# A change to a kernel

A Trainium2 kernel in raw Bass. Each change is traced through the code before it is run; then its result is given, and at the end why.

## The inputs

From the reference program:

~~~python
kernel_name = 'mk_seq_postln_d1_jaxref_r8_814f01'
~~~

The reference program's inputs, by name, type and shape:

~~~text
L0_attn_x: float32 [16, 512, 128]
L0_attn_Wq: float32 [128, 1024]
L0_attn_Wk: float32 [128, 1024]
L0_attn_Wv: float32 [128, 1024]
L0_attn_Wg: float32 [128, 1024]
L0_attn_Wo: float32 [1024, 128]
L0_ffn_lin0_w: float32 [128, 128]
L0_ffn_lin0_b: float32 [128]
L0_ffn_swi1_w1: float32 [128, 128]
L0_ffn_swi1_b1: float32 [128]
L0_ffn_swi1_w2: float32 [128, 128]
L0_ffn_swi1_b2: float32 [128]
L0_ffn_gate_w: float32 [8, 128]
L0_ffn_exp_w1: float32 [8, 128, 128]
L0_ffn_exp_w3: float32 [8, 128, 128]
L0_ffn_exp_w2: float32 [8, 128, 128]
L0_ffn_sh_w1: float32 [128, 256]
L0_ffn_sh_w3: float32 [128, 256]
L0_ffn_sh_w2: float32 [256, 128]
L0_ffn_lin1_w: float32 [128, 128]
L0_ffn_lin1_b: float32 [128]
L0_ffn_swi2_w1: float32 [128, 128]
L0_ffn_swi2_b1: float32 [128]
L0_ffn_swi2_w2: float32 [128, 128]
L0_ffn_swi2_b2: float32 [128]
~~~

## The kernel

This version passes the check below. Parts that the changes do not touch are left out, as marked.

~~~python
import concourse.bass as bass
from concourse import mybir
from contextlib import ExitStack
def gated_linear_attention_and_moe_block(
    nc: bass.Bass,
    x: bass.AP,
    Wq: bass.AP,
    Wk: bass.AP,
    Wv: bass.AP,
    Wg: bass.AP,
    Wo: bass.AP,
    lin0_w: bass.AP,
# ... lines 13 to 31 left out
):
# ... lines 33 to 35 left out
    i32 = mybir.dt.int32
    ALU = mybir.AluOpType
    ACT = mybir.ActivationFunctionType
    AX = mybir.AxisListType
    B, T, D = x.shape
    H = Wq.shape[1] // D
    C = 128
    NC = T // C
    HP = 2
    NP = H // HP
    G = HP * NC
    W = HP * T
    E, _, FH = exp_w1.shape
    NS = sh_w1.shape[1] // FH
    NE = E + NS
# ... lines 51 to 59 stand in the diff
            return ctx.enter_context(nc.sbuf_tensor(name, shape, dt))
        def sem(name):
            return ctx.enter_context(nc.semaphore(name))
        banks = [ctx.enter_context(nc.psum_tensor(f"bank{n}", [128, 512], fp32)) for n in range(8)]
        wq, wk, wg, wvo = ([sb(f"{n}_{part}", [128, H * D], f32r) for part in ("hi", "lo")]
                           for n in ("wq", "wk", "wg", "wvo"))
        ew1, ew3 = ([sb(f"{n}_{part}", [128, NE * FH], f32r) for part in ("hi", "lo")] for n in ("ew1", "ew3"))
        swf = [sb(f"swf_{part}", [128, 2 * 2 * D], f32r) for part in ("hi", "lo")]
        ew2 = [sb(f"ew2_{part}", [128, NE * D], f32r) for part in ("hi", "lo")]
        ew_raw = sb("ew_raw", [128, 3, NE * FH])
        ew1_raw, ew3_raw, ew2_raw = (ew_raw[:, i, :] for i in range(3))
        PARTS = 3
        spread = sb("spread", [PARTS * E, E, 128], bf16)
        eye_bf = sb("eye_bf", [128, 128], bf16)
        gate_rows = sb("gate_rows", [E, D])
        gate_t = sb("gate_t", [128, C])
        lin_b = sb("lin_b", [128, 2])
        swi_b = sb("swi_b", [128, 4])
        swf_b = sb("swf_b", [128, 4])
# ... lines 79 to 86 stand in the diff
        x_nat = sb("x_nat", [128, NC, D])
        xT = [sb(f"xT_{part}", [128, T], f32r) for part in ("hi", "lo")]
        qq_sb = [sb(f"qq_sb{i}", [128, 2, W]) for i in range(2)]
        q_sb = [t[:, 0, :] for t in qq_sb]
        qd_sb = [t[:, 1, :] for t in qq_sb]
        e_sb = sb("e_sb", [128, W // 2])
        k_sb = [sb(f"k_sb{i}", [128, W]) for i in range(2)]
# ... lines 94 to 99 stand in the diff
        sq_lo = sb("sq_lo", [128, 2 * HP, T], bf16)
        kt_sb = sb("kt_sb", [128, HP, NC - 1, 128])
        s_sb = sb("s_sb", [128, HP, NC - 1, D])
        ss_sb = sb("ss_sb", [128, 16])
        rn_sb = [sb(f"rn_sb{i}", [128, 2, HP, NC]) for i in range(2)]
        raw = {"wq": q_sb[0], "wk": q_sb[1], "wg": k_sb[0]}
        wv_raw = k_sb[1]
        wvT = a_sb[1]
        linT = tot_sb[1]
        wo = qd_sb[0][:, :].rearrange("p (h d) -> p h d", h=H)
        lin = qd_sb[1][:, 0:2 * D].rearrange("p (i d) -> p i d", i=2)
        swi = qd_sb[1][:, 2 * D:6 * D].rearrange("p (i n) -> p i n", i=2)
# ... lines 112 to 118 left out
        xt_sb = [[w[:, i * T:(i + 1) * T] for w in wg] for i in range(2)]
        r_sb = [w[:, 0:T] for w in wvo]
        xt32 = k_sb[1][:, 0:T]
# ... lines 122 to 124 left out
        comb_t = sb("comb_t", [PARTS * E, T], bf16)
# ... lines 126 to 128 left out
        gt, eq, eqe = (qd_sb[0][:, n * NC * E * E:(n + 1) * NC * E * E].rearrange("p (t j) -> p t j", j=E) for n in range(3))
# ... lines 130 to 133 left out
        gc_part = [[(wq, wk)[i // 2][part][:, i % 2 * T:(i % 2 + 1) * T] for i in range(4)] for part in range(2)]
        gc = [v_sb[i // 2][:, i % 2 * HP:(i % 2 + 1) * HP, :].rearrange("p c d -> p (c d)") for i in range(4)]
        sg = [sq_sb[:, i, :] for i in range(2)]
        gu = [t[:, :, :, :].rearrange("p h c d -> p (h c d)")[:, 0:T] for t in (kt_sb, s_sb)]
        s2, h_sb = (q_sb[0][:, i * T:(i + 1) * T] for i in range(2))
        s1 = q_sb[1][:, 0:T]
        o_sb = [k_sb[0][:, i * T:(i + 1) * T].rearrange("p (c d) -> p c d", c=NC) for i in range(2)]
        fold_ps = [banks[6], banks[7]]
        pj = [banks[0], banks[1]]
        sc = [banks[2], banks[3]]
# ... lines 144 to 159 left out
        const_dve = sem("const_dve")
# ... lines 161 to 178 left out
        rb_full = sem("rb_full")
        qn_done = sem("qn_done")
        q1_done = sem("q1_done")
        e_done = sem("e_done")
        k_up = sem("k_up")
        q_up = sem("q_up")
        tot_pool = sem("tot_pool")
        tot_done = sem("tot_done")
# ... lines 187 to 192 stand in the diff
        s_done = sem("s_done")
        av_done = sem("av_done")
        res_done = sem("res_done")
        ln_chain = sem("ln_chain")
        ve_done = sem("ve_done")
        rstd_done = sem("rstd_done")
        x1_done = sem("x1_done")
        out_done = [sem(f"out_done{i}") for i in range(2)]
# ... lines 201 to 235 left out
        def await_count(eng, s, count):
            if not (isinstance(count, int) and count <= 0):
                eng.wait_ge(s, count)
        def halves(ap, m):
            return ap.rearrange("p (n two m) -> p n two m", two=2, m=m)
# ... lines 241 to 245 left out
        def block_product(eng, ops, par, P, n):
# ... lines 247 to 249 left out
            else:
                before, count = (tot_pool, P * 2 + n) if n <= 2 else (tot_done, P * 5 + n - 2)
                eng.wait_ge(before, count)
            src = tot(par, m).rearrange("p (n two) -> p n two", two=2)
            ops.tensor_tensor(tot(par, 2 * m), src[:, :, 0], src[:, :, 1], ALU.mult).then_inc(tot_pool if n < 2 else tot_done, 1)
        def even_odd(ap):
            v = ap.rearrange("p (n k i) -> p n k i", k=2, i=2)
            return v[:, :, 0, :], v[:, :, 1, :]
# ... lines 258 to 265 stand in the diff
        @block.sync
        def _(sp):
            sp.dma_start(x_nat[:, :, :], x[0].rearrange("(c t) d -> t c d", t=C)).then_inc(xn_in, 16)
            for name, w in (("wq", Wq), ("wk", Wk), ("wg", Wg)):
                sp.dma_start(raw[name][:, :], w).then_inc(raw_in[name], 16)
            sp.dma_start(wv_raw[:, :], Wv).then_inc(w_in, 16)
            sp.dma_start(wo[:, :, :], Wo.rearrange("(h v) d -> v h d", v=D)).then_inc(w_in, 16)
            sp.dma_start(lin[:, 0, :], lin0_w).then_inc(w_in, 16)
# ... lines 274 to 283 left out
            sp.dma_start(x_all[:, :, :], x.rearrange("b (c t) d -> t (b c) d", t=C)).then_inc(x_in, 16)
            for dst, routed, shared in ((ew1_raw, exp_w1, sh_w1), (ew3_raw, exp_w3, sh_w3)):
                sp.dma_start(dst[:, 0:E * FH].rearrange("p (e f) -> p e f", e=E), routed.rearrange("e d f -> d e f")).then_inc(x_in, 16)
                sp.dma_start(dst[:, E * FH:NE * FH], shared).then_inc(x_in, 16)
# ... lines 288 to 290 left out
            def next_x(b):
                sp.wait_ge(xt_full, b)
                sp.dma_start(x_nat[:, :, :], x[bass.ds(b, 1)].rearrange("a (c t) d -> t (a c) d", t=C)).then_inc(xn_in, 16)
# ... lines 294 to 305 left out
            def store(n, par):
                sp.wait_ge(x1_done, B + n + 1)
                sp.dma_start(out[bass.ds(n, 1)].rearrange("a (c t) d -> t (a c) d", t=C), o_sb[par][:, :, :]).then_inc(out_done[par], 16)
# ... lines 309 to 319 left out
        def pool_setup(pool):
            nc.gpsimd.memset(ident[:, :], 0.0).then_inc(ident_done, 1)
            pool.wait_ge(ident_done, 1)
            nc.gpsimd.affine_select(out=ident[:, :], in_=ident[:, :], compare_op=ALU.not_equal, fill=1.0,
                                    base=0, pattern=[[-1, 128]], channel_multiplier=1).then_inc(ident_done, 1)
            nc.gpsimd.memset(ones[:, :], 1.0).then_inc(const_pool, 1)
            nc.gpsimd.memset(ones_wide[:, :], 1.0).then_inc(const_pool, 1)
            nc.gpsimd.memset(mask_half[:, :, :], 1.0).then_inc(const_pool, 1)
# ... lines 328 to 334 left out
            for i, m in enumerate((2, 4, 8, 16)):
                view = mask_half[:, i, :].rearrange("p (n m) -> p n m", m=m)
# ... lines 337 to 339 left out
                pool.wait_ge(const_pool, 12 + i)
                nc.gpsimd.affine_select(out=spread[:, :, :], in_=spread[:, :, :], compare_op=ALU.not_equal, fill=1.0,
                                        base=-i * E, pattern=[[-1, E], [0, 128]], channel_multiplier=1).then_inc(const_pool, 1)
            for i, m in enumerate((2, 4, 8, 16)):
                view = mask_half[:, i, :].rearrange("p (n m) -> p n m", m=m)
                nc.gpsimd.affine_select(out=view, in_=view, compare_op=ALU.is_ge, fill=0.0,
                                        base=m - 1, pattern=[[2 * m, 64 // m], [0, m]], channel_multiplier=-1).then_inc(const_pool, 1)
        CONST_POOL = 19
# ... lines 348 to 353 stand in the diff
                    pool.wait_ge(sq_full, P * 4 + n + 1)
                    pool.wait_ge(sq_top, P * 4 + n + 1)
                    nc.gpsimd.tensor_tensor(sq_lo[:, n, :], sq_sb[:, n % 2, :], sq_hi[:, n, :], ALU.subtract).then_inc(sq_done, 1)
                def inverse_norms(i):
                    pool.wait_ge(ss_evac, P * 2 + i + 1)
                    nc.gpsimd.tensor_tensor(rn_sb[par][:, i, :, :].rearrange("p h c -> p (h c)"), ss_sb[:, i * G:(i + 1) * G],
                                            expo[:, 0:G], ALU.pow).then_inc(rn_done, 1)
                for n in range(2 * HP - 1):
# ... lines 362 to 364 left out
                await_count(pool, q1_done, (P - 1) * 3)
# ... lines 366 to 401 left out
        def _(pe):
            def transposes_of_x(n):
                pe.wait_ge(xn_in, (n + 1) * 16)
                await_count(pe, qn_done, n * NP * HP - 1)
                for c in range(NC):
                    mm = nc.tensor.transpose(nb_ps[:, c * C:(c + 1) * C], x_nat[:, c, :], ident[:, :])
                mm.then_inc(xt_full, 1)
# ... lines 409 to 415 left out
            def project(p, P, w, n):
                bank = bank_of(P, n)
                col = (p * HP + n % HP) * D
                if n < HP:
                    three_passes(bank[:, :].rearrange("p (n k i) -> p n k i", k=2, i=2), lambda i: w[i][:, col:col + D],
                                 lambda i: xT[i][:, :].rearrange("p (n i k) -> p n k i", k=2, i=2)).then_inc(pj_full, 1)
                else:
                    three_passes(bank[:, :], lambda i: w[i][:, col:col + D], lambda i: xT[i][:, :]).then_inc(pj_full, 1)
            def project_values(p, P, n):
                bank = bank_of(P, 6 + n)
                for i in range(2):
                    c = 2 * n + i
                    mm = three_passes(bank[:, i * HP * D:(i + 1) * HP * D], lambda k: xT[k][:, c * C:(c + 1) * C],
                                      lambda k: wvo[k][:, p * HP * D:(p + 1) * HP * D])
                mm.then_inc(pj_full, 1)
            def sums_of_squares(P, i, n_x):
# ... lines 432 to 438 left out
                for h in range(HP):
                    for c in range(NC):
                        col = (h * NC + c) * SS
                        for part, sq in enumerate((sq_hi, sq_lo)):
                            mm = nc.tensor.matmul((nb_ps, su_ps)[i][:, col:col + SS], sq[:, i * HP + h, c * C:(c + 1) * C],
                                                  ones[:, :], start=part == 0, stop=part == 1)
                mm.then_inc(ss_full, 1)
            def spread_norms(par, P):
                pe.wait_ge(rn_done, P * 2 + 1)
                await_count(pe, s_done, (P - 1) * HP * (NC - 1))
                for h, bank in enumerate((nb_ps, kt_ps)):
                    for c in range(NC):
                        mm = nc.tensor.transpose(bank[:, c * C:(c + 1) * C],
# ... lines 452 to 491 stand in the diff
                    pe.wait_ge(k_up, (P + 1) * 6)
                    if not last:
                        pe.wait_ge(qn_done, (P + 2) * HP)
                else:
                    pe.wait_ge(kt_evac, P * HP + 1)
                for c in range(NC - 1):
                    lo = h * T + c * C
                    mm = nc.tensor.transpose(kt_ps[:, c * C:(c + 1) * C], k_sb[par][:, lo:lo + C], ident[:, :])
                mm.then_inc(kt_full, 1)
            def state_updates(par, P, h):
                pe.wait_ge(kt_evac, P * HP + h + 1)
                pe.wait_ge(pj_evac, (P + 1) * 8)
                if h == 0:
                    await_count(pe, s_done, P * HP * (NC - 1))
                    pe.wait_ge(ss_evac, 2 * (P + 1))
                for c in range(NC - 1):
                    mm = nc.tensor.matmul((su_ps, kt_ps)[h][:, c * D:(c + 1) * D], kt_sb[:, h, c, :],
                                          v_sb[par][:, c, h * D:(h + 1) * D], start=True, stop=True)
# ... lines 510 to 516 stand in the diff
                    await_count(pe, res_done, b)
                for c in range(NC):
                    nc.tensor.matmul(y_ps[:, c * D:(c + 1) * D], at_sb[par][:, h * NC + c, :], v_sb[par][:, c, h * D:(h + 1) * D],
                                     start=p == 0 and h == 0 and c == 0, stop=False, skip_group_check=True)
            def outputs_of_state(p, P, h):
                par = p % 2
                pe.wait_ge(s_done, (P + 1) * HP * (NC - 1))
                pe.wait_ge(q_up, (P + 1) * 6)
                for c in range(1, NC):
                    lo = h * T + c * C
                    mm = nc.tensor.matmul(y_ps[:, c * D:(c + 1) * D], qd_sb[par][:, lo:lo + C], s_sb[:, h, c - 1, :],
                                          start=False, stop=p == NP - 1 and h == HP - 1 and c == NC - 1, skip_group_check=True)
                mm.then_inc(av_done, 1)
# ... lines 530 to 541 left out
            for n in range(2):
                for i in range(4):
                    h = 4 * n + i
                    mm = nc.tensor.transpose(fold_ps[n][:, i * D:(i + 1) * D], wv_raw[:, h * D:(h + 1) * D], ident[:, :])
                mm.then_inc(fold_pe, 1)
            for i in range(2):
                nc.tensor.transpose(sc[0][:, i * D:(i + 1) * D], lin[:, i, :], ident[:, :])
            nc.tensor.transpose(sc[0][:, 2 * D:2 * D + E], gate_rows[:, :], ident[0:E, 0:E]).then_inc(fold_pe, 1)
            for i in range(2):
                for n in range(2):
                    mm = nc.tensor.matmul(sc[1][:, 2 * i + n:2 * i + n + 1], swi[:, i, n * D:(n + 1) * D],
                                          lin_b[:, i:i + 1], start=True, stop=True)
            mm.then_inc(fold_pe, 1)
            sums_of_squares(0, 0, 1)
            pe.wait_ge(fold_sb, 4)
            for n in range(2):
                for i in range(4):
                    h = 4 * n + i
                    mm = nc.tensor.matmul(fold_ps[n][:, i * D:(i + 1) * D],
                                          wvT[:, (n * 4 + i) * D:(n * 4 + i + 1) * D], wo[:, h, :], start=True, stop=True)
                mm.then_inc(fold_pe, 1)
            for i in range(2):
                mm = nc.tensor.matmul(sc[0][:, i * 2 * D:(i + 1) * 2 * D], linT[:, i * D:(i + 1) * D], swi[:, i, :],
                                      start=True, stop=True)
            mm.then_inc(fold_pe, 1)
# ... lines 567 to 570 left out
            for n in range(2):
                project_values(0, 0, n)
            scores(0, 0, 0)
            def body(b, first=False, last=False):
                for p, P, has_prev, has_next in slots(b, first, last):
                    par = p % 2
                    prev_p, next_p = (p - 1) % NP, (p + 1) % NP
                    n_x = b + 2 if p == NP - 1 else b + 1
# ... lines 579 to 585 stand in the diff
                        if p == NP - 1:
                            pe.wait_ge(xt_evac, n_x)
                            pe.wait_ge(x_lo, n_x)
                            project(next_p, P + 1, wq, 0)
                            transposes_of_k(1 - par, P - 1, 1)
                        project(next_p, P + 1, wq, 1)
                    if has_prev and not (has_next and p == NP - 1):
                        transposes_of_k(1 - par, P - 1, 1)
# ... lines 594 to 597 left out
                    scores(par, P, 3)
# ... lines 599 to 603 left out
                    scores(par, P, 4)
# ... lines 605 to 609 left out
                    scores(par, P, 5)
# ... lines 611 to 615 left out
                    scores(par, P, 6)
# ... lines 617 to 621 left out
                    scores(par, P, 7)
                    if has_next:
                        scores(1 - par, P + 1, 0)
# ... lines 625 to 637 left out
            def head_x(n):
                pe.wait_ge(nat_in, (n + 1) * 16)
                for c in range(NC):
                    mm = nc.tensor.transpose(h0_ps[:, c * C:(c + 1) * C], x_nat[:, c, :], ident[:, :])
                mm.then_inc(f_x1T, 1)
# ... lines 643 to 648 left out
            def head_gate(n, par):
                pe.wait_ge(v_xt32, n + 1)
                for c in range(NC):
                    mm = nc.tensor.matmul(h0_ps[:, c * C:(c + 1) * C], xt32[:, c * C:(c + 1) * C], gate_t[:, :],
                                          start=True, stop=True)
                mm.then_inc(f_gate, 1)
            def weights_t(n):
                pe.wait_ge(v_comb, n + 1)
                for c in range(NC):
                    mm = nc.tensor.matmul(h0_ps[0:PARTS * E, c * C:(c + 1) * C],
                                          comb_parts[:, c, :, :].rearrange("p i e -> p (i e)"), eye_bf[:, :], start=True, stop=True)
                mm.then_inc(f_ct, 1)
# ... lines 661 to 690 left out
            def tail_h(n):
                pe.wait_ge(v_h, n + 1)
                for c in range(NC):
                    mm = nc.tensor.transpose(h0_ps[:, c * C:(c + 1) * C], h_sb[:, c * C:(c + 1) * C], ident[:, :])
                mm.then_inc(f_hT, 1)
# ... lines 696 to 726 left out
                        if e == 6 and has_next:
                            if has_prev:
                                pe.wait_ge(res_done, B + n)
                            head_gate(n + 1, 1 - par)
            pe.wait_ge(res_done, B)
            head_x(0)
            head_z(0)
            head_gate(0, 0)
# ... lines 735 to 741 stand in the diff
            ffn(B - 2, last=True)
            for e in range(NE - LAG, NE):
                down(B - 1, 1, e)
            tail_z(B - 1)
            tail_h(B - 1)
        @block.scalar
        def _(act):
            def take_xT(n):
                act.wait_ge(xt_full, n + 1)
                await_count(act, pj_full, n * NP * 8)
                nc.scalar.activation(xT[0][:, :], nb_ps[:, :], ACT.Copy).then_inc(xt_evac, 1)
            def take_tile(par, P, n):
                act.wait_ge(pj_full, P * 8 + n + 1)
                if n == 0:
                    await_count(act, qk_full, (P - 1) * STEPS)
                if n == HP:
                    await_count(act, kt_full, (P - 1) * HP)
                dst = (q_sb, k_sb)[n // HP][par]
                nc.scalar.activation(dst[:, (n % HP) * T:(n % HP + 1) * T], pj[n % 2][:, :], ACT.Copy).then_inc(pj_evac, 1)
            def square(par, P, n):
# ... lines 762 to 764 left out
                src = (q_sb, k_sb)[n // HP][par][:, (n % HP) * T:(n % HP + 1) * T]
                nc.scalar.activation(sq_sb[:, n % 2, :], src, ACT.Square).then_inc(sq_full, 1)
                nc.scalar.activation(sq_hi[:, n, :], src, ACT.Square).then_inc(sq_top, 1)
            def take_gate(par, P):
                for h in range(HP):
                    act.wait_ge(pj_full, P * 8 + 5 + h)
                    if h == 0:
                        await_count(act, q1_done, (P - 1) * 3)
# ... lines 773 to 775 left out
                    nc.scalar.activation(a_sb[par][:, h * T:(h + 1) * T], pj[h][:, :], ACT.Sigmoid).then_inc(pj_evac, 1)
            def take_values(par, P, n):
                act.wait_ge(rn_done, (P + 1) * 2)
                await_count(act, av_done, (P - 1) * HP)
                act.wait_ge(pj_full, P * 8 + 7 + n)
                for i in range(2):
                    for h in range(HP):
                        c = 2 * n + i
                        at = (i * HP + h) * D
                        last = nc.scalar.activation(v_sb[par][:, c, h * D:(h + 1) * D], pj[n][:, at:at + D],
                                                    ACT.Copy, scale=rn_sb[par][:, 1, h, c:c + 1])
                last.then_inc(pj_evac, 1)
            def take_kT(P, h):
                act.wait_ge(kt_full, P * HP + h + 1)
                await_count(act, su_full, (P - 1) * HP + h + 1)
                nc.scalar.activation(kt_sb[:, h, :, :].rearrange("p c k -> p (c k)"), kt_ps[:, 0:(NC - 1) * C],
                                     ACT.Copy).then_inc(kt_evac, 1)
            def first_states(P):
                act.wait_ge(su_full, (P + 1) * HP)
# ... lines 795 to 809 stand in the diff
                act.wait_ge(raw_in[name], 16)
                nc.scalar.activation(w[0][:, :], raw[name][:, :], ACT.Copy).then_inc(w_hi, 1)
            act.wait_ge(w_lo, 3)
            for n in range(2 * HP):
                take_tile(0, 0, n)
                square(0, 0, n)
            act.wait_ge(w_in, W_ALL)
            for n in range(2):
                act.wait_ge(fold_pe, n + 1)
                nc.scalar.activation(wvT[:, n * 4 * D:(n + 1) * 4 * D], fold_ps[n][:, :], ACT.Copy).then_inc(fold_sb, 1)
            act.wait_ge(fold_pe, 3)
            nc.scalar.activation(linT[:, 0:2 * D], sc[0][:, 0:2 * D], ACT.Copy).then_inc(fold_sb, 1)
            nc.scalar.activation(gate_t[:, 0:E], sc[0][:, 2 * D:2 * D + E], ACT.Copy).then_inc(fold_sb, 1)
            for n in range(2):
                act.wait_ge(fold_pe, n + 5)
                nc.scalar.activation(wvo[0][:, n * 4 * D:(n + 1) * 4 * D], fold_ps[n][:, :], ACT.Copy).then_inc(w_hi, 1)
            act.wait_ge(fold_pe, 7)
            nc.scalar.activation(swf[0][:, :], sc[0][:, :], ACT.Copy).then_inc(w_hi, 1)
# ... lines 828 to 830 left out
            def high_experts(n):
                act.wait_ge(x_in, X_ALL)
                w, src = ((ew1, ew1_raw), (ew3, ew3_raw), (ew2, ew2_raw))[n]
                nc.scalar.activation(w[0][:, :], src, ACT.Copy).then_inc(e_hi, 1)
            def body(b, first=False, last=False):
                for p, P, has_prev, has_next in slots(b, first, last):
# ... lines 837 to 847 left out
                        take_kT(P - 1, 1)
                    if has_next:
                        square(1 - par, P + 1, 1)
                        take_tile(1 - par, P + 1, 2)
                        square(1 - par, P + 1, 2)
                    if has_prev:
                        first_states(P - 1)
                    if has_next:
# ... lines 856 to 861 stand in the diff
                        take_values(1 - par, P + 1, 1)
                    take_scores_64(par, P)
                    if p == NP - 2 and not last:
                        take_xT(b + 1)
                    if first and p < 3:
                        high_experts(p)
            body(0, first=True)
            with act.Fori(1, B - 1) as b:
# ... lines 870 to 874 left out
            def head_x(n):
                act.wait_ge(f_x1T, n + 1)
                await_count(act, f_z, n)
                nc.scalar.activation(x1T[0][:, :], h0_ps[:, :], ACT.Copy).then_inc(a_x1T, 1)
# ... lines 879 to 882 left out
            def head_xt(n, par):
                act.wait_ge(v_xt32, n + 1)
                await_count(act, f_u, (n - 1) * NE)
                nc.scalar.activation(xt_sb[par][0][:, :], xt32, ACT.Copy).then_inc(a_xt, 1)
# ... lines 887 to 895 left out
            def high_gc(n, par, e):
# ... lines 897 to 899 left out
                nc.scalar.activation(gc_part[0][(par * NE + e) % 4], gc[(par * NE + e) % 4], ACT.Copy).then_inc(a_gc, 1)
            def take_weights_t(n):
                act.wait_ge(f_ct, n + 1)
                nc.scalar.activation(comb_t[:, :], h0_ps[0:PARTS * E, :], ACT.Copy).then_inc(a_ct, 1)
            def take_r(n):
                act.wait_ge(f_down, (n + 1) * NE)
                await_count(act, f_zo, n)
                nc.scalar.activation(r_sb[0][:, :], r_ps[:, :], ACT.Copy).then_inc(a_r, 1)
# ... lines 908 to 936 left out
            act.wait_ge(av_done, B * NP * HP)
# ... lines 938 to 950 left out
        def _(dve):
            def normalise_q(par, P, h):
                dve.wait_ge(rb_full, P * HP + h + 1)
                seg = q_sb[par][:, h * T:(h + 1) * T]
# ... lines 955 to 958 left out
            def own_products(par, P):
                dve.wait_ge(qn_done, (P + 1) * HP)
                await_count(dve, qk_full, (P - 1) * STEPS + 1)
                nc.vector.tensor_tensor(e_sb[:, :].rearrange("p (n i) -> p n i", i=2), even_odd(q_sb[par])[0],
                                        pairs_of(k_sb[par][:, :])[0], ALU.mult).then_inc(e_done, 1)
            def first_growth(par, P):
                dve.wait_ge(tot_pool, P * 2 + 1)
                grow(par, 1, "k").then_inc(q1_done, 1)
                await_count(dve, av_done, (P - 1) * HP)
                for odd in range(2):
                    by = pairs_of(a_sb[par][:, :])[0] if odd == 0 else \
                        tot(par, 2).rearrange("p (n i) -> p n i", i=2)
                    nc.vector.tensor_tensor(pairs_of(qd_sb[par])[odd], even_odd(q_sb[par])[odd], by, ALU.mult).then_inc(q1_done, 1)
            def grow(par, m, which):
                side = 1 if which == "q" else 0
                buf = (qd_sb if which == "q" else k_sb)[par]
                view = halves(buf[:, :], m)[:, :, side, :]
                by = tot(par, m).rearrange("p (n two) -> p n two", two=2)[:, :, 1 - side:2 - side]
                if 2 * m == C:
                    lo = 1 if which == "q" else 0
                    view = view.rearrange("p (h c) m -> p h c m", h=HP)[:, :, lo:lo + NC - 1, :]
                    by = by.rearrange("p (h c) o -> p h c o", h=HP)[:, :, lo:lo + NC - 1, :]
                    by = by.to_broadcast([128, HP, NC - 1, m])
# ... lines 982 to 1006 stand in the diff
                await_count(dve, av_done, P * HP)
                n = P * HP * (NC - 1)
                for c in range(1, NC - 1):
                    for h in range(HP):
                        dve.wait_ge(s_done, n + (HP if c == 1 else HP * (c - 1) + h + 1))
                        whole = tot(par, C)[:, h * NC + c:h * NC + c + 1]
                        nc.vector.scalar_tensor_tensor(out=s_sb[:, h, c, :], in0=s_sb[:, h, c - 1, :], scalar=whole,
                                                       in1=(su_ps, kt_ps)[h][:, c * D:(c + 1) * D],
                                                       op0=ALU.mult, op1=ALU.add).then_inc(s_done, 1)
            def clamp_sums(P, i):
                dve.wait_ge(ss_full, P * 2 + i + 1)
                await_count(dve, rn_done, (P - 1) * 2 + i + 1)
                nc.vector.tensor_scalar(ss_sb[:, i * G:(i + 1) * G], (nb_ps, su_ps)[i][:, 0:G * SS:SS], L2_EPS * L2_EPS, None,
                                        ALU.max).then_inc(ss_evac, 1)
            def ln_halves(n, y, resid):
                await_count(dve, x1_done, n)
                nc.vector.tensor_tensor(res[:, :, :], y, resid, ALU.add).then_inc(res_done, 1)
# ... lines 1024 to 1026 left out
            def ln_variance(n):
                step = n * (NC + 6) + NC
                dve.wait_ge(ln_chain, step)
                nc.vector.tensor_tensor(lt[:, 0, :], stats[:, :, 1], stats[:, :, 4], ALU.add).then_inc(ln_chain, 1)
                nc.vector.tensor_tensor(lt[:, 1, :], stats[:, :, 1], stats[:, :, 4], ALU.subtract).then_inc(ln_chain, 1)
                nc.vector.tensor_tensor(lt[:, 2, :], stats[:, :, 2], stats[:, :, 5], ALU.add).then_inc(ln_chain, 1)
# ... lines 1033 to 1036 left out
                nc.vector.tensor_scalar(lt[:, 4, :], lt[:, 2, :], 1.0 / D, LN_EPS, ALU.mult, ALU.add).then_inc(ln_chain, 1)
                dve.wait_ge(ln_chain, step + 6)
                await_count(dve, rstd_done, n)
                nc.vector.tensor_tensor(ve[:, :], lt[:, 3, :], lt[:, 4, :], ALU.add).then_inc(ve_done, 1)
            def ln_apply(n, dst):
                dve.wait_ge(rstd_done, n + 1)
                for c in range(NC):
                    last = nc.vector.tensor_scalar(dst(c), res[:, c, :], mean[:, c:c + 1], rstd[:, c:c + 1],
                                                   ALU.subtract, ALU.mult)
                last.then_inc(x1_done, 1)
            y3 = y_ps[:, :].rearrange("p (c d) -> p c d", c=NC)
            def x_rows(b):
                return x_all[:, bass.ds(b * NC, NC), :]
            def ln1_apply(b):
                ln_apply(b, lambda c: x_all[:, bass.ds(b * NC + c, 1), :].rearrange("p o d -> p (o d)"))
            low_xT(0)
            for n, (w, name) in enumerate(((wq, "wq"), (wk, "wk"), (wg, "wg"))):
                dve.wait_ge(w_hi, n + 1)
# ... lines 1055 to 1062 stand in the diff
            for n in range(2):
                dve.wait_ge(w_hi, n + 4)
                cols = slice(n * 4 * D, (n + 1) * 4 * D)
                nc.vector.tensor_tensor(wvo[1][:, cols], fold_ps[n][:, :], wvo[0][:, cols].bitcast(fp32), ALU.subtract).then_inc(w_lo, 1)
# ... lines 1067 to 1073 stand in the diff
            first_growth(0, 0)
            take_own(0, 0)
            def low_experts(n):
                dve.wait_ge(x_in, X_ALL)
                dve.wait_ge(e_hi, n + 1)
                w, src = ((ew1, ew1_raw), (ew3, ew3_raw), (ew2, ew2_raw))[n]
                nc.vector.tensor_tensor(w[1][:, :], src, w[0][:, :].bitcast(fp32), ALU.subtract).then_inc(e_lo, 1)
            def body(b, first=False, last=False):
# ... lines 1082 to 1095 stand in the diff
                                normalise_q(1 - par, P + 1, h)
                        if j == 3:
# ... lines 1098 to 1106 stand in the diff
                            take_level(par, j)
                            for n in range(j - 1, j if j < 5 else 7):
                                block_product(dve, nc.vector, par, P, n)
                        if j == 3 and has_next:
                            clamp_sums(P + 1, 0)
                        if j == 4 and has_prev:
                            states(1 - par, P - 1)
                        if j == 3 and p == 1 and not first:
                            dve.wait_ge(av_done, b * NP * HP)
                            ln_halves(b - 1, y3, x_rows(b - 1))
                        if j == 3 and first and p > 0:
                            low_experts(p - 1)
                        if j == 5 and p == 1 and not first:
                            ln_variance(b - 1)
                        if j == 3 and p == 2 and not first:
                            ln1_apply(b - 1)
                        if j == 5 and has_next:
                            clamp_sums(P + 1, 1)
                    if has_next:
# ... lines 1126 to 1132 stand in the diff
                        take_own(1 - par, P + 1)
                    grow(par, HALF[7], "q").then_inc(q_up, 1)
                    if p == NP - 2 and not last:
                        low_xT(b + 1)
            body(0, first=True)
            with dve.Fori(1, B - 1) as b:
                body(b)
            body(B - 1, last=True)
            P = B * NP - 1
            states(P % 2, P)
            dve.wait_ge(av_done, B * NP * HP)
            ln_halves(B - 1, y3, x_rows(B - 1))
# ... lines 1145 to 1149 left out
            def head_z(n):
# ... lines 1151 to 1153 left out
                nc.vector.scalar_tensor_tensor(out=xt32, in0=h1_ps[:, :], scalar=swf_b[:, 1:2], in1=s1,
                                               op0=ALU.add, op1=ALU.mult).then_inc(v_xt32, 1)
# ... lines 1156 to 1164 left out
            def logits(n):
                dve.wait_ge(f_gate, n + 1)
                g3 = h0_ps[:, :].rearrange("p (c e) -> p c e", c=NC)[:, :, 0:E]
                nc.vector.tensor_reduce(lmax[:, :], g3, axis=AX.X, op=ALU.max).then_inc(v_top, 1)
                dve.wait_ge(v_top, n * TOP + 1)
                await_count(dve, a_ex, n)
                nc.vector.tensor_tensor(lg[:, :, :], g3, lmax[:, :].rearrange("p (c o) -> p c o", o=1).to_broadcast([128, NC, E]),
                                        ALU.subtract).then_inc(v_lg, 1)
            def rank_experts(n):
                four = lambda t: t[:, :, :].rearrange("p (c e) j -> p c e j", e=E)
                of_j = ex[:, :, :].rearrange("p c (o j) -> p c o j", o=1).to_broadcast([128, NC, E, E])
                of_e = ex[:, :, :].rearrange("p c (e o) -> p c e o", o=1).to_broadcast([128, NC, E, E])
                first_of = earlier[:, :, :].rearrange("p (o e) j -> p o e j", o=1).to_broadcast([128, NC, E, E])
# ... lines 1178 to 1184 left out
                nc.vector.tensor_tensor(four(gt), four(gt), four(eqe), ALU.add).then_inc(v_top, 1)
                dve.wait_ge(v_top, top + 5)
                nc.vector.tensor_reduce(rank[:, :, :], four(gt), axis=AX.X, op=ALU.add).then_inc(v_top, 1)
            def choose(n):
# ... lines 1189 to 1193 left out
                nc.vector.tensor_reduce(den[:, :], picked[:, :, :], axis=AX.X, op=ALU.add).then_inc(v_top, 1)
# ... lines 1195 to 1197 left out
                nc.vector.tensor_tensor(comb[:, :, :], picked[:, :, :],
                                        rden[:, :].rearrange("p (c o) -> p c o", o=1).to_broadcast([128, NC, E]),
# ... lines 1200 to 1222 left out
            def tail_z(n):
                dve.wait_ge(a_s2, n + 1)
                await_count(dve, f_hT, n)
                nc.vector.scalar_tensor_tensor(out=h_sb, in0=h1_ps[:, :], scalar=swf_b[:, 3:4], in1=s2,
                                               op0=ALU.add, op1=ALU.mult).then_inc(v_h, 1)
# ... lines 1228 to 1296 left out
~~~

## The check

Each version is built for the chip and then run in the instruction-level simulator with its race detector on. The run must end, and the outputs must be finite and agree with the reference within bounds. A version can fail by a data race, a semaphore race, a deadlock, NaN or inf, wrong values, a read of memory that it has not written, or a refusal by the build. The simulator fills memory that was never written with NaN and refuses most reads of bytes that still belong to an earlier tile. The race detector takes semaphore waits and drains, with what follows from them, as order. Queue order serves between TensorE's matmuls and transposes, except in the row-tile case below; on another engine it does not order a compute instruction's write after an earlier compute instruction's read, whatever the distance. It also counts as data races, when nothing orders them, two engines on one PSUM bank and 32-partition quadrant, reads included; two matmuls from different row tiles of one tiling mode into one bank and quadrant; and two Pool instructions in which different Q7 cores both read or both write the same 16 partitions, the cores being counted from each operand's start partition. A wait on an engine's compute instruction covers its earlier compute instructions. Most reads of SBUF or PSUM bytes last written under another tensor's name are refused, padding included.

## Change 1, to the kernel above

~~~diff
--- before.py
+++ after.py
@@ -51,9 +51,13 @@
     TOPK = 4
     LN_EPS = 1e-5
     L2_EPS = 1e-12
-    STEPS = 8
+    STEPS = 7
+    EVACS = 6
     SS = 32
-    HALF = {j: 2 ** (j - 1) for j in range(2, STEPS)}
+    SB = 32
+    NB = C // SB
+    HB = SB // 2
+    HALF = {j: 2 ** (j - 1) for j in range(2, 8)}
     ctx = ExitStack()
     with ctx:
         def sb(name, shape, dt=fp32):
@@ -79,8 +83,10 @@
         ident = sb("ident", [128, 128])
         ones = sb("ones", [128, SS], bf16)
         ones_wide = sb("ones_wide", [128, 128])
-        mask_odd = sb("mask_odd", [128, 64])
+        mask_even = sb("mask_even", [128, HB])
+        mask_odd = sb("mask_odd", [128, HB])
         mask_half = sb("mask_half", [128, 4, 64])
+        mask_sub = sb("mask_sub", [128, 4, HB])
         earlier = sb("earlier", [128, E, E])
         expo = sb("expo", [128, 16])
         x_all = sb("x_all", [128, B * NC, D])
@@ -94,6 +100,7 @@
         a_sb = [sb(f"a_sb{i}", [128, W]) for i in range(2)]
         tot_sb = [sb(f"tot_sb{i}", [128, W]) for i in range(2)]
         at_sb = [sb(f"at_sb{i}", [128, G, C]) for i in range(2)]
+        diag_sb = sb("diag_sb", [128, G, SB])
         v_sb = [sb(f"v_sb{i}", [128, NC, HP * D]) for i in range(2)]
         sq_sb = sb("sq_sb", [128, 2, T])
         sq_hi = sb("sq_hi", [128, 2 * HP, T], bf16)
@@ -187,6 +194,8 @@
         qk_full = sem("qk_full")
         sc_evac = sem("sc_evac")
         sc_act = sem("sc_act")
+        at_zero = sem("at_zero")
+        at_diag = sem("at_diag")
         kt_full = sem("kt_full")
         kt_evac = sem("kt_evac")
         su_full = sem("su_full")
@@ -258,8 +267,10 @@
         def pairs_of(ap):
             v = ap.rearrange("p (n i k) -> p n i k", k=2, i=2)
             return v[:, :, :, 0], v[:, :, :, 1]
-        def bank_of_step(j):
-            return sc[(j + 1) % 2]
+        ORDER = (0, 1, 3, 4, 5, 6, 7)
+        WIDTH = {0: HB, 1: SB, 3: HB, 4: HB, 5: HB, 6: SB, 7: 2 * SB}
+        def columns(par, j):
+            return sc[(par * STEPS + ORDER.index(j) + 1) % 2][:, 0:G * WIDTH[j]]
         def slots(b, first, last):
             for p in range(NP):
                 yield p, b * NP + p, not (first and p == 0), not (last and p == NP - 1)
@@ -348,6 +359,8 @@
         @block.gpsimd
         def _(pool):
             pool_setup(pool)
+            for i in range(2):
+                nc.gpsimd.memset(at_sb[i][:, :, :], 0.0).then_inc(at_zero, 1)
             def norms(par, P):
                 await_count(pool, ss_full, P * 2)
                 def low_square(n):
@@ -452,40 +465,41 @@
                                                  rn_sb[par][:, 0, h, c:c + 1].to_broadcast([128, 128]), ident[:, :])
                     mm.then_inc(rb_full, 1)
             def scores(par, P, j):
-                bank = bank_of_step(j)
+                out = columns(par, j)
                 if j == 0:
                     await_count(pe, sc_act, P * 3 - 1)
                     pe.wait_ge(e_done, P + 1)
-                    nc.tensor.matmul(bank[:, :], ones_wide[:, :], e_sb[:, :], start=True, stop=True).then_inc(qk_full, 1)
-                    return
-                if j < 3:
-                    if j == 1:
-                        await_count(pe, sc_act, P * 3)
-                    else:
-                        pe.wait_ge(sc_evac, P * 8 + 1)
-                    pe.wait_ge(q1_done, 3 * (P + 1))
-                    for c in range(NC):
-                        lo = (j - 1) * T + c * C
-                        moving = qq_sb[par][:, :, lo:lo + C].rearrange("p w (n two m) -> p w n two m", two=2, m=2)[:, :, :, 1, :]
-                        mm = nc.tensor.matmul(bank[:, c * C:(c + 1) * C].rearrange("p (w n m) -> p w n m", w=2, m=2),
-                                              k_sb[par][:, lo:lo + C], moving, start=True, stop=True)
+                    for n in range(NB):
+                        moving = e_sb[:, :].rearrange("p (g n t) -> p g n t", n=NB, t=HB)[:, :, n, :]
+                        mm = nc.tensor.matmul(out[n * SB:(n + 1) * SB, :].rearrange("p (g t) -> p g t", t=HB),
+                                              ones_wide[:, 0:SB], moving, start=True, stop=True)
                     mm.then_inc(qk_full, 1)
                     return
-                pe.wait_ge(sc_evac, P * 8 + j + 1)
+                if j == 1:
+                    await_count(pe, sc_act, P * 3)
+                    pe.wait_ge(q1_done, 3 * (P + 1))
+                    for g in range(G):
+                        for n in range(NB):
+                            lo = g * C + n * SB
+                            moving = qq_sb[par][:, :, lo:lo + SB].rearrange("p w (n two m) -> p w n two m", two=2, m=2)[:, :, :, 1, :]
+                            mm = nc.tensor.matmul(out[n * SB:(n + 1) * SB, g * SB:(g + 1) * SB].rearrange("p (w n m) -> p w n m", w=2, m=2),
+                                                  k_sb[par][:, lo:lo + SB], moving, start=True, stop=True)
+                    mm.then_inc(qk_full, 1)
+                    return
+                pe.wait_ge(sc_evac, P * EVACS + {3: 1, 4: 3, 5: 4, 6: 5, 7: 6}[j])
                 pe.wait_ge(k_up, P * 6 + j - 2)
                 pe.wait_ge(q_up, P * 6 + j - 2)
+                m = HALF[j]
                 for g in range(G):
-                    lo = g * C
-                    if j < 6:
-                        mm = nc.tensor.matmul(bank[:, g * 64:(g + 1) * 64], k_sb[par][:, lo:lo + C],
-                                              halves(qd_sb[par][:, lo:lo + C], HALF[j])[:, :, 1, :], start=True, stop=True)
-                        continue
-                    m = HALF[j]
-                    for n in range(64 // m):
-                        left = lo + 2 * m * n
-                        mm = nc.tensor.matmul(bank[2 * m * n:2 * m * n + m, g * 64 + m * n:g * 64 + m * (n + 1)],
-                                              k_sb[par][:, left:left + m], qd_sb[par][:, left + m:left + 2 * m],
-                                              start=True, stop=True)
+                    for n in range(NB if j < 6 else C // (2 * m)):
+                        left = g * C + (n * SB if j < 6 else 2 * m * n)
+                        if j < 6:
+                            mm = nc.tensor.matmul(out[n * SB:(n + 1) * SB, g * HB:(g + 1) * HB], k_sb[par][:, left:left + SB],
+                                                  halves(qd_sb[par][:, left:left + SB], m)[:, :, 1, :], start=True, stop=True)
+                        else:
+                            mm = nc.tensor.matmul(out[2 * m * n:2 * m * n + m, g * m:(g + 1) * m],
+                                                  k_sb[par][:, left:left + m], qd_sb[par][:, left + m:left + 2 * m],
+                                                  start=True, stop=True)
                 mm.then_inc(qk_full, 1)
             def transposes_of_k(par, P, h, last=False):
                 if h == 0:
@@ -510,7 +524,7 @@
                 mm.then_inc(su_full, 1)
             def outputs_of_chunk(p, P, b, h):
                 par = p % 2
-                pe.wait_ge(sc_evac, (P + 1) * 8)
+                pe.wait_ge(at_diag, (P + 1) * NB)
                 pe.wait_ge(sc_act, (P + 1) * 3)
                 pe.wait_ge(pj_evac, (P + 1) * 8)
                 if p == 0 and h == 0:
@@ -579,7 +593,6 @@
                     if has_next and p < NP - 1:
                         project(next_p, P + 1, wq, 0)
                     scores(par, P, 1)
-                    scores(par, P, 2)
                     if has_prev:
                         transposes_of_k(1 - par, P - 1, 0)
                     if has_next:
@@ -735,7 +748,7 @@
             pe.wait_ge(s_done, B * NP * HP * (NC - 1))
             pe.wait_ge(kt_evac, B * NP * HP)
             pe.wait_ge(e_lo, 3)
-            pe.wait_ge(const_dve, 2)
+            pe.wait_ge(const_dve, 5)
             ffn(0, first=True)
             with pe.Fori(1, B // 2 - 1) as i:
                 ffn(2 * i)
@@ -795,15 +808,22 @@
                 await_count(act, av_done, P * HP)
                 for h in range(HP):
                     nc.scalar.activation(s_sb[:, h, 0, :], (su_ps, kt_ps)[h][:, 0:D], ACT.Copy).then_inc(s_done, 1)
+            def spread_diagonal(par, P):
+                act.wait_ge(sc_evac, (P + 1) * EVACS)
+                if isinstance(P, int) and P == 0:
+                    act.wait_ge(at_zero, 2)
+                await_count(act, av_done, (P - 1) * HP)
+                for n in range(NB):
+                    rows = slice(n * SB, (n + 1) * SB)
+                    nc.scalar.activation(at_sb[par][rows, :, rows], diag_sb[rows, :, :], ACT.Copy).then_inc(at_diag, 1)
             def take_scores_32(par, P):
+                act.wait_ge(qk_full, P * STEPS + 6)
+                s = columns(par, 6).rearrange("p (g t) -> p g t", t=SB)
+                nc.scalar.activation(at_sb[par][0:32, :, 32:64], s[0:32, :, :], ACT.Copy).then_inc(sc_act, 1)
+                nc.scalar.activation(at_sb[par][64:96, :, 96:128], s[64:96, :, :], ACT.Copy).then_inc(sc_act, 1)
+            def take_scores_64(par, P):
                 act.wait_ge(qk_full, P * STEPS + 7)
-                act.wait_ge(sc_evac, (P + 1) * 8)
-                s = bank_of_step(6)[:, :].rearrange("p (g t) -> p g t", t=64)
-                nc.scalar.activation(at_sb[par][0:32, :, 32:64], s[0:32, :, 0:32], ACT.Copy).then_inc(sc_act, 1)
-                nc.scalar.activation(at_sb[par][64:96, :, 96:128], s[64:96, :, 32:64], ACT.Copy).then_inc(sc_act, 1)
-            def take_scores_64(par, P):
-                act.wait_ge(qk_full, P * STEPS + 8)
-                s = bank_of_step(7)[:, :].rearrange("p (g t) -> p g t", t=64)
+                s = columns(par, 7).rearrange("p (g t) -> p g t", t=64)
                 nc.scalar.activation(at_sb[par][0:64, :, 64:128], s[0:64, :, :], ACT.Copy).then_inc(sc_act, 1)
             take_xT(0)
             for w, name in ((wq, "wq"), (wk, "wk"), (wg, "wg")):
@@ -856,6 +876,7 @@
                         take_tile(1 - par, P + 1, 3)
                         square(1 - par, P + 1, 3)
                         take_gate(1 - par, P + 1)
+                    spread_diagonal(par, P)
                     take_scores_32(par, P)
                     if has_next:
                         take_values(1 - par, P + 1, 0)
@@ -982,25 +1003,23 @@
                 elif m > 1:
                     by = by.to_broadcast([128, W // (2 * m), m])
                 return nc.vector.tensor_tensor(view, view, by, ALU.mult)
-            def keep_masked(dst, s, mask, groups):
-                nc.vector.tensor_tensor(dst, s, mask.rearrange("p (o t) -> p o t", o=1).to_broadcast([128, groups, 64]),
+            def keep_masked(dst, s, mask):
+                nc.vector.tensor_tensor(dst, s, mask.rearrange("p (o t) -> p o t", o=1).to_broadcast([128, G, HB]),
                                         ALU.mult).then_inc(sc_evac, 1)
-            def keep_level(par, j, first_group, groups, s):
+            def keep_level(j, s):
                 m = HALF[j]
-                dst = at_sb[par][:, first_group:first_group + groups, :]\
-                    .rearrange("p g (n two m) -> p g n two m", two=2, m=m)[:, :, :, 1, :]
-                mask = mask_half[:, j - 2, :].rearrange("p (o n m) -> p o n m", o=1, m=m)\
-                    .to_broadcast([128, groups, 64 // m, m]).bitcast(i32)
+                dst = diag_sb[:, :, :].rearrange("p g (n two m) -> p g n two m", two=2, m=m)[:, :, :, 1, :]
+                mask = mask_sub[:, j - 2, :].rearrange("p (o n m) -> p o n m", o=1, m=m)\
+                    .to_broadcast([128, G, HB // m, m]).bitcast(i32)
                 nc.vector.copy_predicated(dst, mask, s.rearrange("p g (n m) -> p g n m", m=m)).then_inc(sc_evac, 1)
             def take_own(par, P):
-                await_count(dve, av_done, (P - 1) * HP)
+                await_count(dve, at_diag, P * NB)
                 dve.wait_ge(qk_full, P * STEPS + 1)
-                s = bank_of_step(0)[:, :].rearrange("p (g t) -> p g t", t=64)
-                keep_masked(at_sb[par][:, :, 0::2], s, ident[:, 0::2], G)
-            def merged(h):
-                return bank_of_step(1 + h)[:, :].rearrange("p (c w t) -> p c w t", w=2, t=64)
+                keep_masked(diag_sb[:, :, 0::2], columns(par, 0).rearrange("p (g t) -> p g t", t=HB), mask_even[:, :])
+            def merged(par):
+                return columns(par, 1).rearrange("p (g w t) -> p g w t", w=2, t=HB)
             def take_level(par, j):
-                keep_level(par, j, 0, G, bank_of_step(j)[:, :].rearrange("p (g t) -> p g t", t=64))
+                keep_level(j, columns(par, j).rearrange("p (g t) -> p g t", t=HB))
             def states(par, P):
                 dve.wait_ge(su_full, (P + 1) * HP)
                 dve.wait_ge(tot_done, (P + 1) * 5)
@@ -1055,8 +1074,14 @@
                 nc.vector.tensor_tensor(w[1][:, :], raw[name][:, :], w[0][:, :].bitcast(fp32), ALU.subtract).then_inc(w_lo, 1)
             dve.wait_ge(const_pool, CONST_POOL)
             dve.wait_ge(ident_done, 2)
-            nc.vector.tensor_tensor(mask_odd[:, :], ident[:, 0::2], ident[:, 1::2], ALU.add).then_inc(const_dve, 1)
             nc.vector.tensor_copy(eye_bf[:, :], ident[:, :]).then_inc(const_dve, 1)
+            by_place = ident[:, :].rearrange("p (n t two) -> p two t n", n=NB, two=2)
+            nc.vector.tensor_reduce(mask_even[:, :], by_place[:, 0, :, :], axis=AX.X, op=ALU.add).then_inc(const_dve, 1)
+            nc.vector.tensor_reduce(mask_odd[:, :], by_place[:, 1, :, :], axis=AX.X, op=ALU.add).then_inc(const_dve, 1)
+            nc.vector.tensor_reduce(mask_sub[:, :, :], mask_half[:, :, :].rearrange("p i (n t) -> p i t n", n=NB),
+                                    axis=AX.X, op=ALU.add).then_inc(const_dve, 1)
+            dve.wait_ge(const_dve, 4)
+            nc.vector.tensor_tensor(mask_odd[:, :], mask_odd[:, :], mask_even[:, :], ALU.add).then_inc(const_dve, 1)
             dve.wait_ge(fold_pe, 4)
             nc.vector.tensor_tensor(swf_b[:, :], swi_b[:, :], sc[1][:, 0:4], ALU.add).then_inc(fold_bias, 1)
             clamp_sums(0, 0)
@@ -1067,7 +1092,7 @@
             dve.wait_ge(w_hi, 6)
             nc.vector.tensor_tensor(swf[1][:, :], sc[0][:, :], swf[0][:, :].bitcast(fp32), ALU.subtract).then_inc(w_lo, 1)
             clamp_sums(0, 1)
-            dve.wait_ge(const_dve, 1)
+            dve.wait_ge(const_dve, 5)
             for h in range(HP):
                 normalise_q(0, 0, h)
             own_products(0, 0)
@@ -1082,14 +1107,12 @@
                 for p, P, has_prev, has_next in slots(b, first, last):
                     par = p % 2
                     qk = P * STEPS
-                    for h in range(HP):
-                        dve.wait_ge(qk_full, qk + 2 + h)
-                        keep_masked(at_sb[par][:, h * NC:(h + 1) * NC, 1::2], merged(h)[:, :, 0, :], mask_odd[:, :], NC)
-                    dve.wait_ge(sc_evac, P * 8 + 3)
+                    dve.wait_ge(qk_full, qk + 2)
+                    keep_masked(diag_sb[:, :, 1::2], merged(par)[:, :, 0, :], mask_odd[:, :])
                     grow(par, 2, "q").then_inc(q_up, 1)
+                    dve.wait_ge(sc_evac, P * EVACS + 2)
                     grow(par, 2, "k").then_inc(k_up, 1)
-                    for h in range(HP):
-                        keep_level(par, 2, h * NC, NC, merged(h)[:, :, 1, :])
+                    keep_level(2, merged(par)[:, :, 1, :])
                     for j in range(3, 7):
                         if j == 6 and has_next:
                             for h in range(HP):
@@ -1098,9 +1121,9 @@
                             dve.wait_ge(tot_pool, P * 2 + 2)
                         else:
                             dve.wait_ge(tot_done, P * 5 + j - 3)
-                        dve.wait_ge(qk_full, qk + j + 1)
+                        dve.wait_ge(qk_full, qk + j)
                         if j < 6:
-                            dve.wait_ge(sc_evac, P * 8 + j + 2)
+                            dve.wait_ge(sc_evac, P * EVACS + j)
                         grow(par, HALF[j], "q").then_inc(q_up, 1)
                         grow(par, HALF[j], "k").then_inc(k_up, 1)
                         if j < 6:
@@ -1126,7 +1149,7 @@
                         own_products(1 - par, P + 1)
                     if has_next:
                         first_growth(1 - par, P + 1)
-                    dve.wait_ge(qk_full, qk + 8)
+                    dve.wait_ge(qk_full, qk + 7)
                     dve.wait_ge(tot_done, P * 5 + 4)
                     grow(par, HALF[7], "k").then_inc(k_up, 1)
                     if has_next:
~~~

### Trace

1. Hunks in order.
- Constants: `STEPS = 7`, `EVACS = 6`, `SB = 32`, `NB = 4`, `HB = 16`; `HALF` keeps keys 2..7.
- New SBUF: `mask_even` [128,16], `mask_sub` [128,4,16], `diag_sb` [128,G,32]; `mask_odd` shrinks to [128,16].
- New semaphores `at_zero`, `at_diag`.
- `columns(par, j)` replaces `bank_of_step`; picks `sc[0]`/`sc[1]` (banks 2, 3).
- Pool zeroes both `at_sb`.
- PE `scores`: 32-partition output blocks; new `sc_evac` counts.
- `outputs_of_chunk` waits on `at_diag`; `scores(par, P, 2)` removed; `const_dve` 5.
- ACT: `spread_diagonal` added; `take_scores_32` loses its `sc_evac` wait.
- DVE: evacuations write `diag_sb`; masks by `tensor_reduce`; waits renumbered.

2. Shapes. Banks of 512 fp32 hold `[c*C]` for all c and `xT` is [128,T] copied from one bank, so T = 512, NC = 4, G = 8, W = 1024; h runs to 8, so NP = 4. Widths `G * WIDTH[j]`: 128, 256, 128, 128, 128, 256, 512, all within one bank. `e_sb` has 512 columns = 8·4·16, matching `(g n t)`. SBUF growth is about 1.3 KiB per partition; the total cannot be formed.

3. Banks. Index `(par*7 + pos + 1) % 2`. par 0: j0→sc[1], j1→sc[0], j3→1, j4→0, j5→1, j6→0, j7→1. par 1: j0→0, j1→1, j3→0, j4→1, j5→0, j6→1, j7→0. With NP even, par follows P, so banks alternate without a break. `qk_full` after each step: 7P+1 (j0), +2 (j1), +3 (j3), +4, +5, +6 (j6), +7 (j7).

4. `sc_evac` on DVE per P: `take_own` 6P+1, odd `keep_masked` +2, `keep_level(2)` +3, levels 3, 4, 5 give +4, +5, +6. Does each PE write follow the reader of the bank two steps back?
- j3 follows j0: waits 6P+1, `take_own`. Closed.
- j4 follows j1: waits +3, both merged reads. Closed.
- j5 follows j3: +4; j6 follows j4: +5; j7 follows j5: +6.
- j0 of P follows j6 of P−1: `sc_act` 3P−1, the two `take_scores_32` copies; P=0 gives −1, skipped.
- j1 follows j7 of P−1: `sc_act` 3P.
For P=1: 7, 9, 10, 11, 12, and `sc_act` 2, 3. All match their readers.

5. DVE waits on `qk_full`: `qk + 2` for merged, `qk + j` for j=3..6 equals the step's count, `qk + 7`. In-place `grow` of `k_sb`/`qd_sb` by HALF[j] follows `scores` j this way; `grow(par, 2, "q")` follows `qk + 2`, the only step reading that state. ACT waits +6 and +7 match j6, j7. `own_products` waits `(P-1)*STEPS + 1`, j0 of P−1, last reader of `e_sb`. `take_tile` waits `(P-1)*STEPS`, j7 of P−2, last score reader of that parity.

6. Does ACT collide with DVE in a score bank? `take_scores_32` reads j6's bank; DVE's last read there is level 4 (6P+5), which PE awaited before j6. `take_own(P+1)` reads the same bank after `qk_full` 7(P+1)+1, which follows `sc_act` 3P+2. `take_scores_64` reads j5's bank after PE's wait for 6P+6. The dropped `sc_evac` wait is thus covered through PE.

7. `diag_sb` writes on DVE. `take_own` writes even columns, the odd `keep_masked` writes odd columns: disjoint, and together every byte, before any predicated copy. `dve.wait_ge(sc_evac, P * EVACS + 2)` stands before `keep_level(2)`. For j=3,4,5 the waits 6P+3, +4, +5 each name the previous level's write. Write after write is ordered throughout.

8. `diag_sb` across engines. `spread_diagonal` waits `(P+1)*EVACS`, then reads. The next writer, `take_own(P+1)`, waits `at_diag` (P+1)·4, all four copies; at P=0 the count is 0, skipped. Until `at_diag` arrives `sc_evac` cannot pass 6(P+1), so that wait is met by one increment.

9. Is there a cycle through `at_diag`? `spread_diagonal(P)` sits after `take_gate(P+1)` on ACT and needs level 5 of P, `av_done` (P−1)·2 and, once, `at_zero` 2. The passing `take_scores_32` at this same spot already required level 5 (`(P+1)*8`), and `take_gate`'s position is unchanged. `av_done` (P−1)·2 was awaited by `take_values(P)` one trip earlier. `take_own(P+1)` already needs j0 of P+1, which needs `take_scores_32(P)`, placed after `spread_diagonal(P)`; the new wait adds no edge beyond that. Relaxed PE waits (j3 at +1) are met sooner. No cycle forms.

10. `at_sb`. Pool memsets, two different tensors; ACT waits `at_zero` 2 at P=0, where `first=True` makes b and P ints. All later ACT writes and, via `at_diag`, PE reads follow. Write after PE's read of P−2: `av_done` (P−1)·HP, before all three ACT writers in that trip. ACT regions: diagonal 32-blocks, [0:32,32:64], [64:96,96:128], [0:64,64:128]; disjoint. The rest, [32:64,0:32], [96:128,64:96], [64:128,0:64], stays zero. The two memsets write one-to-one core slices from partition 0, so no two cores share partitions. No alias of `at_sb` appears in the printed lines.

11. Tiling. Outputs start at partitions 0/32/64/96 with M=32, K=128 from partition 0: column tiles of one row tile. The Trainium skill, "TensorE: Matmul & The Clock Gate", ties the column tile to the output's start partition at those four values; its XBUS note marks quadrant 3 of the `xbus_sel` table as unsupported, though 4×4 packing is reported measured. Whether the builder accepts partition 96 is not stated. The Trainium skill, "PSUM — Partial Sum Buffer", says `first_mm` clears bits and not data; every score matmul is `start=True, stop=True` on disjoint columns, so nothing accumulates. Every partition DVE reads is written: n=0..3 covers 128.

12. Masks. `by_place[:, 0]` sums `ident[p, 32n+2t]` over n: 1 at t=(p mod 32)/2 for even p. `mask_odd` after the add is 1 at t=⌊(p mod 32)/2⌋, the old mask folded per block. The add follows `const_dve` 4; readers follow 5. `mask_half` keeps column (n, ·) where row lies in [2mn, 2mn+m−1]; the upper select is printed, the lower is left out. Column 16·blk + t belongs to rows of block blk for m ≤ 16, so the sum over n is 0 or 1 and its i32 view is zero or non-zero. Any other left-out `const_dve` wait is not visible.

13. Values. j0: all 32 rows of block n receive the column sums for even tokens of block n; `mask_even` picks the diagonal. j1: `moving` is w2·n8·m2 = 32 columns; g = h·NC + c gives `lo` = h·T + c·C + 32n as before. The w=0 half lands on `diag_sb[:, :, 1::2]`, 16 columns, w=1 on level 2. Levels: `HB // m` = 8, 4, 2, 1 groups. j6: `out[64n:64n+32, g*32:…]` read as `s[0:32]`, `s[64:96]`. j7: `out[0:64, g*64:…]`. Indices agree.

14. Weighing. No certain fault appears. The riskiest new access is `take_own` overwriting `diag_sb` under ACT's reads, closed by `await_count(dve, at_diag, P * NB)`. The residual risk is a build refusal of matmul outputs at partition 96. The forecast is a pass.

Verdict before the run: it passes the check (chance of passing: 72 in 100).

### Result

The version passed the check. It also gave the right result on a Trainium2 chip.

## Why change 1 passed

A near version failed with a data race:

~~~text
PsumBankConflict: PSUM bank conflict (core 0): PE WRITE(bank2) and the earlier DVE READ(bank2) both use PSUM bank 2, partitions 0-31, and nothing orders them: the earlier instruction is DVE instruction #26 and engine PE is only synchronized with DVE instructions through #25.
Prior Instruction I-7527 : DVE CopyPredicated wait:S[sc_evac]>=2 out=[dt.float32@diag_sb_set+2:[[256, 128], [4, 64], [1, 2]]] in=[dt.int32@mask_sub_set:[[64, 128], [0, 8], [1, 16]], dt.float32@bank2_set+16:[[512, 128], [32, 8], [1, 16]]]  update:S[sc_evac]++1
[cut]
~~~

From that version to this one (the hunks that bear on the fault; 6 others are left out):

~~~diff
--- before.py
+++ after.py
@@ -268,8 +268,8 @@
             v = ap.rearrange("p (n i k) -> p n i k", k=2, i=2)
             return v[:, :, :, 0], v[:, :, :, 1]
-        def columns(j):
-            bank, lo, n = {0: (1, 0, G * HB), 1: (0, 0, G * SB), 3: (0, G * SB, G * HB), 4: (1, G * HB, G * HB),
-                           5: (0, G * (SB + HB), G * HB), 6: (1, G * SB, G * SB), 7: (0, 0, G * 2 * SB)}[j]
-            return sc[bank][:, lo:lo + n]
+        ORDER = (0, 1, 3, 4, 5, 6, 7)
+        WIDTH = {0: HB, 1: SB, 3: HB, 4: HB, 5: HB, 6: SB, 7: 2 * SB}
+        def columns(par, j):
+            return sc[(par * STEPS + ORDER.index(j) + 1) % 2][:, 0:G * WIDTH[j]]
         def slots(b, first, last):
             for p in range(NP):
@@ -486,8 +487,7 @@
                     mm.then_inc(qk_full, 1)
                     return
+                pe.wait_ge(sc_evac, P * EVACS + {3: 1, 4: 3, 5: 4, 6: 5, 7: 6}[j])
                 pe.wait_ge(k_up, P * 6 + j - 2)
                 pe.wait_ge(q_up, P * 6 + j - 2)
-                if j == 7:
-                    pe.wait_ge(sc_evac, (P + 1) * EVACS)
                 m = HALF[j]
                 for g in range(G):
@@ -1109,9 +1109,9 @@
                     qk = P * STEPS
                     dve.wait_ge(qk_full, qk + 2)
-                    keep_masked(diag_sb[:, :, 1::2], merged()[:, :, 0, :], mask_odd[:, :])
+                    keep_masked(diag_sb[:, :, 1::2], merged(par)[:, :, 0, :], mask_odd[:, :])
                     grow(par, 2, "q").then_inc(q_up, 1)
+                    dve.wait_ge(sc_evac, P * EVACS + 2)
                     grow(par, 2, "k").then_inc(k_up, 1)
-                    dve.wait_ge(sc_evac, P * EVACS + 2)
-                    keep_level(2, merged()[:, :, 1, :])
+                    keep_level(2, merged(par)[:, :, 1, :])
                     for j in range(3, 7):
                         if j == 6 and has_next:
~~~

The riskiest place is the pair of score banks. With `STEPS = 7`, `columns(par, j)` alternates `sc[0]` and `sc[1]` across slots, so each PE write must follow the reader two steps back. `pe.wait_ge(sc_evac, P * EVACS + {3: 1, 4: 3, 5: 4, 6: 5, 7: 6}[j])` gives that order; the two `sc_act` waits cover j=0 and j=1.

The near version put j=1 and j=3 in disjoint columns of `sc[0]`, which is `banks[2]`, and, among steps j=3 to j=7, waited on `sc_evac` only at j=7. The message's prior instruction, I-7527, waits `sc_evac>=2` and reads `bank2_set+16`: `keep_level(2, merged()[:, :, 1, :])` at P=0. The PE write is cut from the message; it is likely `scores` j=3, whose `k_up` wait is met by `grow(par, 2, "k")`, one DVE instruction earlier (#25 against #26).

The rule comes from the message and from the Trainium skill, "PSUM — Partial Sum Buffer": two engines on one bank and quadrant collide even at different columns, with an error and wrong reads.

In this version j=3 writes the other bank, and j=4, the next writer of j=1's bank, waits for count 3, that very copy. The old kernel had alternating banks and `P * 8 + j + 1`.

The trace in hindsight. The forecast was right. Steps 3 and 4 decided it: the alternation and the `sc_evac` counts recount correctly. Step 5 holds: j=1 is the only reader of `qd_sb` before `grow(par, 2, "q")`. Step 2 overstates the SBUF growth: 1024 + 256 + 64 + 64 bytes replace the old 256 of `mask_odd`, about 1.1 KiB net per partition. Step 11 is false in "on disjoint columns": the matmuls over n write the same columns in different quadrants. Also, j=7 has M=64, not 32. Nothing accumulates all the same, since each has `start=True`. The build and the chip run settle step 11's doubt on partition 96. Step 12 rested on left-out lines for the lower select of `mask_half`; step 9 on left-out waits in `take_gate`. The right values and the finished run settle both.

To carry over. When a change reassigns matmul steps to PSUM banks, list each step's bank and check that every PE write waits for the last ScalarE or VectorE read of that bank and quadrant, even where the columns are disjoint.
